# A change to a kernel

A Trainium2 kernel in raw Bass. Each change is traced through the code before it is run; then its result is given, and at the end why.

## The inputs

The reference program's inputs, by name, type and shape:

~~~text
L0_attn_x: float32 [8, 1024, 256]
L0_attn_W1: float32 [256, 1024]
L0_attn_b1: float32 [1024]
L0_attn_W2: float32 [256, 256]
L0_attn_b2: float32 [256]
L0_attn_gamma: float32 [256]
L0_attn_beta: float32 [256]
L0_ffn_ln1_g: float32 [256]
L0_ffn_ln1_b: float32 [256]
L0_ffn_w1: float32 [1024, 256]
L0_ffn_b1: float32 [1024]
L0_ffn_ln2_g: float32 [1024]
L0_ffn_ln2_b: float32 [1024]
L0_ffn_w2: float32 [256, 1024]
L0_ffn_b2: float32 [256]
~~~

## The kernel

This version passes the check below.

~~~python
import numpy as np
import concourse.bass as bass
from concourse import mybir
from contextlib import ExitStack
F32 = mybir.dt.float32
F32R = mybir.dt.float32r
BF16 = mybir.dt.bfloat16
ALU = mybir.AluOpType
ACT = mybir.ActivationFunctionType
P = 128
NB, SEQ, D = 8, 1024, 256
HEADS, DH = 16, 16
HID = 1024
EPS = 1e-5
DC = D // P
HC = HID // P
T = SEQ // P
HPC = P // DH
HALF = 512
NH = SEQ // HALF
PAIR = 2 * P
NP = T // 2
PARTS = 2
QROWS = PARTS * DH
TERMS = PARTS * QROWS
PAIRS = HEADS // 2
PPC = PAIRS // DC
BANK_PAIR = (0, 2, 1, 3)
GROUPS = DC * NH * 2 * T
PHASE = GROUPS // DC
RUN = 2 * T
ROUND = 1.5 * 2.0 ** 23
WROTE = 16 * PARTS
K_STACKED = 16 * 6
Q_STACKED = 16 * 4
ROUNDS = GROUPS // 2
WARM = (26, 8)
TABLE = (
    "zt.0",
    "zs.0 zt.1",
    "",
    "a.0",
    "zs.1",
    "a.1",
    "zs.2 zs.3 zt.2",
    "vs.1 a.2 zt.3",
    "a.3",
    "",
    "px y.1 u.1.1 u.1.0",
    "",
    "k.1.0 q.1.0 y.0",
    "",
    "u.0.0",
    "",
    "",
    "k.1.1",
    "q.1.1",
    "",
    "u.0.1 y.2",
    "f1.0.0",
    "",
    "f1.0.1 f1.1.0 f1.1.1 f1.2.0 f1.2.1 gelu.0 y.3 ln2.0 f1.3.0",
    "f1.3.1",
    "nrm2.0",
    "f1.4.0",
    "g.0.0",
    "g.0.1 f1.4.1",
    "",
    "f1.5.0 f2.0 f1.5.1",
    "gelu.1 f1.6.0 g.1.0 gelu.2 g.1.1 ln2.1 f1.6.1",
    "nrm2.1",
    "f2.1",
    "g.2.0 f1.7.0",
    "",
    "",
    "ln1 g.2.1 f1.7.1",
    "",
    "xn.0 ln2.2 f2.2",
    "g.3.0",
    "g.3.1 nrm2.2 xt.0",
    "xn.1 f2.3",
    "",
    "g.4.0 g.4.1",
    "xt.1",
    "xn.2 f2.4 xt.2",
    "",
    "k.0.0",
    "g.5.0",
    "g.5.1 gelu.3 v.0 xn.3 v.1",
    "f2.5",
    "ln2.3",
    "xt.3 v.2",
    "nrm2.3",
    "q.0.0 g.6.0",
    "",
    "k.0.1 g.6.1",
    "q.0.1",
    "f2.6",
    "g.7.0 v.3",
    "g.7.1",
    "",
    "vs.0 f2.7",
)
def parsed(row):
    return [(n.split(".")[0], *map(int, n.split(".")[1:])) for n in row.split()]
SLOTS = [parsed(row) for row in TABLE]
assert len(SLOTS) == GROUPS
OPENING = parsed("ln1 xn.0 xn.1 xt.0 xt.1 xn.2 k.0.0 q.0.0 xt.2 xn.3 v.0 xt.3 v.1 k.0.1 q.0.1 v.2 v.3 vs.0")
CLOSING = {25: parsed("zs.0 zt.0 zt.1"), 26: parsed("a.0"), 27: parsed("zs.1"), 28: parsed("a.1")}
POST = ("zt", "zs", "a")
def is_next(s):
    return s[0] in ("ln1", "xn", "xt", "v") or s[0] in ("k", "q", "vs") and s[1] == 0
FILLERS = ("zt", "a", "u", "f1", "g", "f2", "xt", "k", "q", "v")
ORDER = [s for g in range(GROUPS) for s in SLOTS[g]]
assert sorted(OPENING) == sorted(s for s in ORDER if is_next(s))
CLOSED = [s for n in sorted(CLOSING) for s in CLOSING[n]]
def steps_of(b, n):
    for g in (2 * n, 2 * n + 1):
        for s in SLOTS[g]:
            x = b + 1 if is_next(s) else b - 1 if s[0] in POST else b
            if 0 <= x < NB:
                yield x, s
    if b == NB - 1:
        for s in CLOSING.get(n, ()):
            yield b, s
REMAINING = [s for s in ORDER if s[0] in POST and s not in CLOSED]
SEQUENCE = ([(0, s) for s in OPENING] + [xs for b in range(NB) for n in range(ROUNDS) for xs in steps_of(b, n)]
            + [(NB - 1, s) for s in REMAINING])
PIECES = [xs for xs in SEQUENCE if xs[1][0] in FILLERS]
PLACE = {xs: n for n, xs in enumerate(PIECES)}
assert len(PLACE) == len(PIECES) and len(set(SEQUENCE)) == len(SEQUENCE) == NB * len(ORDER)
OPENED = sum(s[0] in FILLERS for s in OPENING)
assert not any(s[0] in FILLERS for n in range(2) for _, s in steps_of(0, n))
def in_order(*steps):
    places = [ORDER.index((n.split(".")[0], *map(int, n.split(".")[1:]))) for n in steps]
    assert places == sorted(places), steps
assert CLOSED.index(("a", 0)) < CLOSED.index(("zs", 1)) and min(CLOSING) >= 3 * RUN // 2 + 1
assert max(g for g in range(GROUPS) if {("f2", 3), ("f1", T - 1, 1)} & set(SLOTS[g])) < 2 * min(CLOSING)
in_order("a.0", "zs.2")
in_order("a.1", "zs.3")
in_order("a.3", "y.0", "f1.1.1", "y.3")
in_order("a.3", "px", "y.1", "ln1")
in_order("px", "y.2", "f1.5.1", "ln1", "xn.0")
in_order("px", "f2.0")
for _n in ("k.1.0", "q.1.0", "k.1.1", "q.1.1", "u.0.0", "u.0.1", "u.1.0", "u.1.1"):
    in_order("a.3", _n, "f1.0.0")
for _i in range(NP):
    in_order(f"y.{_i}", f"f1.{_i}.0")
    in_order(f"nrm2.{_i}", f"g.{2 * _i}.0", f"g.{2 * _i}.1", f"f2.{2 * _i}",
             f"g.{2 * _i + 1}.0", f"g.{2 * _i + 1}.1", f"f2.{2 * _i + 1}")
for _i in range(NP):
    in_order(f"g.{_i}.1", f"xt.{_i}")
in_order("vs.1", "f1.4.0")
in_order("g.5.1", "v.0")
Y_ORDER = [s[1] for s in ORDER if s[0] == "y"]
def bank_of(x, step):
    return PLACE[x, step] % 2
def turn_of(x, step):
    return PLACE[x, step] // 2 + 1
def hybrid_block_kernel(nc, x, W1, b1, b1c, W2, b2, gamc, betc, l1gc, l1bc, w1T, fb1, l2gc, l2bc, w2T, fb2, out):
    xv = x.rearrange("b (p t) d -> b p t d", p=P)
    ov = out.rearrange("b (p t) d -> b p t d", p=P)
    kd = [nc.dram_tensor(f"k_scratch{c}", [HPC, QROWS, SEQ], F32, kind="Internal").ap() for c in range(DC)]
    qd = [nc.dram_tensor(f"q_scratch{c}", [HPC, QROWS, SEQ], F32, kind="Internal").ap() for c in range(DC)]
    ctx = ExitStack()
    with ctx:
        top = [nc.sbuf_base + (-nc.sbuf_base) % 64]
        def at(name, shape, dt, offset):
            return nc.alloc_sbuf_tensor_at(name, shape, dt, offset=offset)
        def sb(name, shape, dt):
            offset = top[0]
            size = int(np.prod(shape[1:])) * (2 if dt == BF16 else 4)
            top[0] = offset + size + (-size) % 32
            return at(name, shape, dt, offset)
        QS = sb("QS", [P, PPC, SEQ], F32R)
        ks_at = top[0]
        KS = sb("KS", [P, PAIRS, SEQ], F32R)
        V = sb("V", [P, T, HEADS // 2, 3 * DH], F32)
        uz_at = top[0]
        uz = sb("uz", [P, DC, SEQ], F32)
        attn_at = top[0]
        attn = sb("attn", [P, 3, 4, HALF], F32)
        W1h = sb("W1h", [P, DC, 4 * D], F32R)
        W1l = sb("W1l", [P, DC, 4 * D], F32R)
        Wq1 = sb("Wq1", [P, DC, HID], F32R)
        Wq2 = sb("Wq2", [P, HC, D], F32R)
        W2h = sb("W2h", [P, DC, D], F32R)
        W2l = sb("W2l", [P, DC, D], F32R)
        vraw_at = top[0]
        vraw = sb("vraw", [P, T, D], F32)
        hid45 = at("hid45", [P, 2, HID], F32, vraw_at)
        hid67 = sb("hid67", [P, 2, HID], F32)
        xh_at = top[0]
        xp = sb("xp", [P, NP, 2, DC, PAIR], F32R)
        hid03 = at("hid03", [P, 4, HID], F32, xh_at)
        hT_at = top[0]
        yT = sb("yT", [P, 2, DC, PAIR], F32R)
        hg_at = top[0]
        hgh = sb("hgh", [P, 2, HALF], F32R)
        hgl = sb("hgl", [P, 2, HALF], F32R)
        part_at = top[0]
        part = sb("part", [P, T, D], F32)
        xin_at = top[0]
        xin = sb("xin", [P, T, D], F32)
        yX = at("yX", [P, NP - 2, 2, DC, PAIR], F32R, xin_at)
        fb1b = sb("fb1b", [P, HID], F32)
        kst = sb("kst", [P, PARTS, HALF], F32R)
        qst = sb("qst", [P, PARTS, HALF], F32R)
        normed = sb("normed", [P, 2, D], F32)
        tmp = sb("tmp", [P, HALF], F32)
        bvb = sb("bvb", [P, D], F32)
        cst = sb("cst", [P, D], F32)
        ident = sb("ident", [P, P], F32)
        b1s = sb("b1s", [P, 4 * DC], F32)
        gam = sb("gam", [P, DC], F32)
        bet = sb("bet", [P, DC], F32)
        l1g = sb("l1g", [P, DC], F32)
        l1b = sb("l1b", [P, DC], F32)
        l2g = sb("l2g", [P, HC], F32)
        l2b = sb("l2b", [P, HC], F32)
        epst = sb("epst", [P, 2 * T], F32)
        mhalf = sb("mhalf", [P, 2 * T], F32)
        st1 = sb("st1", [P, T, 6], F32)
        mv1 = sb("mv1", [P, T, 2], F32)
        rp1 = sb("rp1", [P, 2 * T], F32)
        rs1 = sb("rs1", [P, 2 * T], F32)
        rat = sb("rat", [P, T], F32)
        ratq = sb("ratq", [P, T], F32)
        st2 = sb("st2", [P, 2, 2, 6], F32)
        mv2 = sb("mv2", [P, 2, 2], F32)
        rp2 = sb("rp2", [P, 2], F32)
        rs2 = sb("rs2", [P, 2], F32)
        st3 = sb("st3", [P, 2, 6], F32)
        mv3 = sb("mv3", [P, T, 2], F32)
        rp3 = sb("rp3", [P, 2], F32)
        rs3 = sb("rs3", [P, T], F32)
        asum = sb("asum", [P, 2], F32)
        cm = sb("cm", [P, 2], F32)
        scl = sb("scl", [P, 2], F32)
        cq = sb("cq", [P, 2], F32)
        zX = at("zX", [P, 2, DC, PAIR], F32R, hg_at)
        w1raw = at("w1raw", [P, DC, 4 * D], F32, attn_at)
        wfraw = at("wfraw", [P, DC, HID], F32, ks_at + 4 * PPC * SEQ)
        wsraw = at("wsraw", [P, HC, D], F32, ks_at + 4 * PPC * SEQ + 4 * DC * HID)
        w2raw = at("w2raw", [P, DC * D], F32, hT_at)
        b2b = at("b2b", [P, D], F32, hT_at + 4 * DC * D)
        fb2b = at("fb2b", [P, D], F32, hT_at + 4 * (DC + 1) * D)
        bcasts = at("bcasts", [P, 2 * DC + HC, P], F32, uz_at)
        ones = at("ones", [P, P], F32, uz_at + 4 * (2 * DC + HC) * P)
        onesm = at("onesm", [P, P], F32, uz_at + 4 * (2 * DC + HC + 1) * P)
        junk = at("junk", [P, HC * D], F32, part_at)
        w2g = tmp
        SP = ctx.enter_context(nc.psum_tensor("scores", [P, 4, HALF], F32))
        OP = ctx.enter_context(nc.psum_tensor("outs", [P, 2, HALF], F32))
        FP = ctx.enter_context(nc.psum_tensor("fill", [P, 2, HALF], F32))
        def sem(name):
            return ctx.enter_context(nc.semaphore(name))
        s_w1 = sem("w1_loaded")
        s_w1s = sem("w1_split")
        s_b1 = sem("projection_biases_loaded")
        s_wf = sem("wf_loaded")
        s_ws = sem("ws_loaded")
        s_vec = sem("vectors_loaded")
        s_abs = sem("abs_summed")
        s_tot = sem("abs_total")
        s_ident = sem("identity_made")
        s_const = sem("pool_constants")
        s_ones = sem("ones_made")
        s_bc = sem("setup_operands")
        s_tern = sem("ternary_weights")
        s_cmm = sem("setup_products")
        s_setup = sem("setup_done")
        s_x = sem("x_loaded")
        s_norm = sem("normed_pair")
        s_mv1, s_rs1 = sem("input_moments"), sem("input_rstd")
        s_rat = sem("ratio_of_rstds")
        s_mv2, s_rs2 = sem("hidden_moments"), sem("hidden_rstd")
        s_mv3, s_rs3 = sem("z_moments"), sem("z_rstd")
        s_fill = [sem("filled0"), sem("filled1")]
        s_evac = [sem("evacuated0"), sem("evacuated1")]
        s_xh = sem("x_high_part")
        s_split = sem("qk_split")
        s_kw = sem("k_parts_written")
        s_qw = sem("q_parts_written")
        s_kst = [[[sem(f"k_stacked{c}_{h}_{o}") for o in range(2)] for h in range(NH)] for c in range(DC)]
        s_qst = [[sem(f"q_stacked{h}_{o}") for o in range(2)] for h in range(NH)]
        s_v = sem("v_ready")
        s_score = sem("scores_ready")
        s_silu = sem("attn_ready")
        s_av = sem("av_done")
        s_z = sem("z_ready")
        s_zs = sem("z_split")
        s_ht = sem("h_split")
        s_gelu = sem("gelu_done")
        s_hn = sem("hidden_normed")
        s_hg = sem("hidden_split")
        s_out = sem("out_written")
        block = ctx.enter_context(nc.Block())
        def wait_filled(eng, x, step):
            eng.wait_ge(s_fill[bank_of(x, step)], turn_of(x, step))
        def wait_evacuated(eng, x, step):
            eng.wait_ge(s_evac[bank_of(x, step)], turn_of(x, step))
        def y_of(i):
            return yT if i in (0, NP - 1) else yX[:, i - 1, :, :, :]
        def z_of(x, i):
            return (yT, yT, zX, yT)[i] if x == NB - 1 else (yT, zX, yT, zX)[i]
        def hid_pair(i):
            return hid03[:, 2 * i:2 * i + 2, :] if i < NP // 2 else (hid45, hid67)[i - NP // 2][:, :, :]
        def hid_of(t):
            return hid_pair(t // 2)[:, t % 2, :]
        def normed_of(x, i):
            return tmp[:, :].rearrange("p (j n) -> p j n", j=2) if (x, i) == (0, 1) else normed[:, :, :]
        def attn_of(g):
            return attn[:, 2 if g % 2 else g // 2 % 2, :, :]
        def last_opened(bank):
            return [s for s in OPENING if s[0] in FILLERS and bank_of(0, s) == bank][-1]
        @block.sync
        def _(sp):
            def load_x(b):
                for ts in (slice(0, T // 2), slice(T // 2, T)) if b == 0 else (slice(0, T),):
                    sp.dma_start(xin[:, ts, :], xv[b, :, ts, :]).then_inc(s_x, 16)
            def write_parts(x, c, h):
                if x and h == 0:
                    sp.wait_ge(s_score, 2 * GROUPS * (x - 1) + 2 * PHASE * (c + 1))
                cols = slice(h * HALF, (h + 1) * HALF)
                n = 2 * (NH * c + h)
                sp.wait_ge(s_split, 8 * x + n + 1)
                for r in range(PARTS):
                    sp.dma_start(kd[c][:, r * DH:(r + 1) * DH, cols], kst[:, r, :].bitcast(F32)).then_inc(s_kw, 16)
                sp.wait_ge(s_split, 8 * x + n + 2)
                for r in range(PARTS):
                    sp.dma_start(qd[c][:, r * DH:(r + 1) * DH, cols], qst[:, r, :].bitcast(F32)).then_inc(s_qw, 16)
            def load_k(x, c, h, o):
                sp.wait_ge(s_kw, 4 * WROTE * x + WROTE * (NH * c + h + 1))
                pairs = slice(c * PPC + o, (c + 1) * PPC, 2)
                cols = slice(h * HALF, (h + 1) * HALF)
                kv = kd[c].rearrange("(e w) r n -> e r w n", e=2)
                for e in range(2):
                    for at_row, first, rows in ((0, 0, QROWS), (QROWS, DH, DH), (QROWS + DH, 0, DH)):
                        sp.dma_start(KS[e * TERMS + at_row:e * TERMS + at_row + rows, pairs, cols].bitcast(F32),
                                     kv[e, first:first + rows, o::2, cols]).then_inc(s_kst[c][h][o], 16)
            def load_q(x, c, h, o):
                if x or c:
                    user = GROUPS * x if c else GROUPS * (x - 1) + PHASE
                    sp.wait_ge(s_score, 2 * (user + RUN * (h + 1)))
                sp.wait_ge(s_qw, 4 * WROTE * x + WROTE * (NH * c + h + 1))
                cols = slice(h * HALF, (h + 1) * HALF)
                qv = qd[c].rearrange("(e w) r n -> e r w n", e=2)
                for e in range(2):
                    for at_row in (0, QROWS):
                        sp.dma_start(QS[e * TERMS + at_row:e * TERMS + at_row + QROWS, o::2, cols].bitcast(F32),
                                     qv[e, :, o::2, cols]).then_inc(s_qst[h][o], 16)
            def store(x, i):
                wait_evacuated(sp, x, ("a", 2 * i + 1))
                ts = slice(i * T // 2, (i + 1) * T // 2)
                sp.dma_start(ov[x, :, ts, :], part[:, ts, :]).then_inc(s_out, 16)
            def body(b):
                if b:
                    for i in range(2):
                        store(b - 1, i)
                for h in range(NH):
                    write_parts(b, 1, h)
                    if b == 0 and h == 0:
                        sp.wait_ge(s_tern, 2)
                    for o in range(2):
                        load_k(b, 1, h, o)
                for h in range(NH):
                    for o in range(2):
                        load_q(b, 1, h, o)
                if b < NB - 1:
                    wait_evacuated(sp, b, ("f1", T - 3, 1))
                    load_x(b + 1)
                    for h in range(NH):
                        write_parts(b + 1, 0, h)
                        for o in range(2):
                            load_k(b + 1, 0, h, o)
                        for o in range(2):
                            load_q(b + 1, 0, h, o)
            load_x(0)
            sp.dma_start(w1raw[:, :, :], W1.rearrange("(c p) n -> p c n", p=P)).then_inc(s_w1, 16)
            sp.dma_start(b1s[:, :], b1c).then_inc(s_b1, 16)
            sp.dma_start(bvb[:, :], b1[D:2 * D].partition_broadcast(P)).then_inc(s_b1, 16)
            sp.dma_start(wfraw[:, :, :], w1T.rearrange("(c p) n -> p c n", p=P)).then_inc(s_wf, 16)
            sp.dma_start(wsraw[:, :, :], w2T.rearrange("(c p) n -> p c n", p=P)).then_inc(s_ws, 16)
            sp.dma_start(w2raw[:, :].rearrange("p (c n) -> p c n", c=DC), W2.rearrange("(c p) n -> p c n", p=P)).then_inc(s_vec, 16)
            for dst, src in ((gam, gamc), (bet, betc), (l1g, l1gc), (l1b, l1bc), (l2g, l2gc), (l2b, l2bc)):
                sp.dma_start(dst[:, :], src).then_inc(s_vec, 16)
            for dst, src in ((fb1b, fb1), (b2b, b2), (fb2b, fb2)):
                sp.dma_start(dst[:, :], src.partition_broadcast(P)).then_inc(s_vec, 16)
            for h in range(NH):
                write_parts(0, 0, h)
                for o in range(2):
                    load_k(0, 0, h, o)
                    if h or o:
                        load_q(0, 0, h, o)
            for b in range(NB):
                body(b)
            for i in range(2):
                store(NB - 1, i)
            sp.wait_ge(s_out, 32 * NB)
        @block.gpsimd
        def _(pool):
            nc.gpsimd.memset(ident[:, :], 0.0)
            nc.gpsimd.memset(epst[:, :], EPS).then_inc(s_const, 1)
            nc.gpsimd.memset(mhalf[:, :], -0.5).then_inc(s_const, 1)
            pool.drain()
            nc.gpsimd.affine_select(out=ident[:, :], in_=ident[:, :], compare_op=ALU.not_equal, fill=1.0,
                                    base=0, pattern=[[-1, P]], channel_multiplier=1).then_inc(s_ident, 1)
            nc.gpsimd.tensor_tensor(rs1[:, 0:T // 2], epst[:, 0:T // 2], mhalf[:, 0:T // 2], ALU.pow)
            def rsqrt(out_ap, in_ap, tmp_ap, n, done):
                nc.gpsimd.tensor_tensor(tmp_ap, in_ap, epst[:, 0:n], ALU.add)
                pool.drain()
                nc.gpsimd.tensor_tensor(out_ap, tmp_ap, mhalf[:, 0:n], ALU.pow).then_inc(done, 1)
            def input_rstd(b):
                for hf in range(2) if b == 0 else ():
                    ts = slice(hf * T // 2, (hf + 1) * T // 2)
                    pool.wait_ge(s_mv1, hf + 1)
                    nc.gpsimd.tensor_tensor(rp1[:, ts], mv1[:, ts, 1], epst[:, ts], ALU.add)
                    pool.drain()
                    nc.gpsimd.tensor_tensor(rs1[:, ts], rp1[:, ts], mhalf[:, ts], ALU.pow).then_inc(s_rs1, 1)
                if b:
                    pool.wait_ge(s_mv1, b + 2)
                if b:
                    nc.gpsimd.tensor_tensor(rp1[:, 0:T], mv1[:, :, 1], epst[:, 0:T], ALU.add)
                    pool.drain()
                    nc.gpsimd.tensor_tensor(rs1[:, 0:T], rp1[:, 0:T], mhalf[:, 0:T], ALU.pow).then_inc(s_rs1, 1)
                nc.gpsimd.tensor_tensor(rp1[:, T:2 * T], rp1[:, 0:T], epst[:, 0:T], ALU.mult)
                pool.drain()
                nc.gpsimd.tensor_tensor(rp1[:, T:2 * T], rp1[:, T:2 * T], mv1[:, :, 1], ALU.add)
                pool.drain()
                nc.gpsimd.tensor_tensor(rs1[:, T:2 * T], rp1[:, T:2 * T], mhalf[:, T:2 * T], ALU.pow)
                pool.drain()
                nc.gpsimd.tensor_tensor(rat[:, :], rs1[:, 0:T], rs1[:, T:2 * T], ALU.mult)
                pool.drain()
                nc.gpsimd.tensor_tensor(rat[:, :], rat[:, :], rp1[:, 0:T], ALU.mult).then_inc(s_rat, 1)
            def step(x, kind, *a):
                if kind in ("zt", "ln2", "ln1"):
                    pool.drain()
                if kind == "zt":
                    pool.wait_ge(s_mv3, NP * x + a[0] + 1)
                    rsqrt(rs3[:, 2 * a[0]:2 * a[0] + 2], mv3[:, 2 * a[0]:2 * a[0] + 2, 1], rp3[:, :], 2, s_rs3)
                elif kind == "ln2":
                    pool.wait_ge(s_mv2, NP * x + a[0] + 1)
                    rsqrt(rs2[:, :], mv2[:, :, 1], rp2[:, :], 2, s_rs2)
                elif kind == "ln1":
                    input_rstd(x)
            pool.wait_ge(s_const, 2)
            step(0, "ln1")
            nc.gpsimd.memset(V[:, :, :, :], 0.0).then_inc(s_const, 1)
            for b in range(NB):
                for n in range(ROUNDS):
                    for x, s in steps_of(b, n):
                        step(x, *s)
            for s in REMAINING:
                step(NB - 1, *s)
        @block.scalar
        def _(act):
            def silu_group(b, g):
                for hf in range(2):
                    act.wait_ge(s_score, 2 * GROUPS * b + 2 * g + hf + 1)
                    nc.scalar.activation(attn_of(g)[:, 2 * hf:2 * hf + 2, :], SP[:, 2 * hf:2 * hf + 2, :],
                                         ACT.Silu).then_inc(s_silu, 1)
            def project(x, step, out_ap, col):
                wait_filled(act, x, step)
                k = bank_of(x, step)
                nc.scalar.activation(out_ap, FP[:, k, :], ACT.Silu, bias=b1s[:, col:col + 1]).then_inc(s_evac[k], 1)
            def place_v(x, c):
                wait_evacuated(act, x, ("v", NP - 1))
                if x:
                    act.wait_ge(s_av, GROUPS * (x - 1) + PHASE * (c + 1))
                pairs = slice(c * HPC // 2, (c + 1) * HPC // 2)
                src = vraw[:, :, c * P:(c + 1) * P].rearrange("p t (j o d) -> p t j o d", o=2, d=DH)
                for o in range(2):
                    ins = nc.scalar.activation(V[:, :, pairs, 2 * o * DH:2 * o * DH + DH], src[:, :, :, o, :], ACT.Silu)
                ins.then_inc(s_v, 1)
            def step(x, kind, *a):
                me = (kind, *a)
                if kind == "xt":
                    wait_filled(act, x, me)
                    k, i = bank_of(x, me), a[0]
                    nc.scalar.activation(xp[:, i, 0, :, :],
                                         FP[:, k, :].rearrange("p (c n) -> p c n", c=DC), ACT.Copy).then_inc(s_xh, 1)
                elif kind in ("k", "q"):
                    c, h = a
                    dst, wrote = (kst, s_kw) if kind == "k" else (qst, s_qw)
                    if x or c or h:
                        act.wait_ge(wrote, WROTE * (4 * x + NH * c + h))
                    project(x, me, dst[:, 1, :].bitcast(F32), (3 if kind == "k" else 2) * DC + c)
                elif kind == "u":
                    c, h = a
                    project(x, me, uz[:, c, h * HALF:(h + 1) * HALF], c)
                elif kind == "vs":
                    place_v(x, a[0])
                elif kind == "gelu":
                    i = a[0]
                    wait_evacuated(act, x, ("f1", 2 * i + 1, 1))
                    rows = hid_pair(i)
                    nc.scalar.activation(rows, rows, ACT.Gelu).then_inc(s_gelu, 1)
            def body(b):
                for n in range(ROUNDS):
                    for g in (2 * n, 2 * n + 1):
                        silu_group(b, g)
                    for x, s in steps_of(b, n):
                        step(x, *s)
            def sum_of_abs(i):
                w, loaded = ((wfraw, s_wf), (wsraw, s_ws))[i]
                act.wait_ge(loaded, 16)
                if i:
                    act.wait_ge(s_abs, i)
                nc.scalar.activation(junk[:, :], w[:, :, :].rearrange("p c n -> p (c n)"), ACT.Abs,
                                     accum_out=asum[:, i:i + 1]).then_inc(s_abs, 1)
            def load_first_q():
                act.wait_ge(s_qw, WROTE)
                qv = qd[0].rearrange("(e w) r n -> e r w n", e=2)
                for e in range(2):
                    for at_row in (0, QROWS):
                        act.dma_start(QS[e * TERMS + at_row:e * TERMS + at_row + QROWS, 0::2, 0:HALF].bitcast(F32),
                                      qv[e, :, 0::2, 0:HALF]).then_inc(s_qst[0][0], 16)
            nc.scalar.preload_act_table(ACT.Silu)
            act.wait_ge(s_b1, 32)
            for s in OPENING:
                if s[0] == "vs":
                    act.wait_ge(s_const, 3)
                step(0, *s)
                if s == ("xt", NP - 1):
                    load_first_q()
                if s in (("v", 1), ("q", 0, 1)):
                    sum_of_abs(int(s[0] == "q"))
            for b in range(NB):
                body(b)
        @block.vector
        def _(dve):
            V_ = nc.vector
            def split_w1(part, half):
                cols = slice(half * 2 * D, (half + 1) * 2 * D)
                if part == 0:
                    dve.wait_ge(s_w1, 16)
                    V_.tensor_copy(W1h[:, :, cols], w1raw[:, :, cols])
                else:
                    dve.drain()
                    V_.tensor_tensor(W1l[:, :, cols], w1raw[:, :, cols], W1h[:, :, cols].bitcast(F32),
                                     ALU.subtract).then_inc(s_w1s, 1)
            def setup_broadcasts():
                V_.memset(onesm[:, :], 1.0 / D)
                dve.wait_ge(s_vec, 16 * 10)
                for c in range(DC):
                    cols = slice(c * D, (c + 1) * D)
                    V_.tensor_scalar(w2g[:, cols], w2raw[:, cols], gam[:, c:c + 1], None, ALU.mult)
                dve.wait_ge(s_ones, 1)
                for n in range(2 * DC + HC):
                    v = (bet[:, n:n + 1] if n < DC else l2b[:, n - DC:n - DC + 1] if n < DC + HC
                         else l1b[:, n - DC - HC:n - DC - HC + 1])
                    ins = V_.tensor_scalar(bcasts[:, n, :], ones[:, :], v, None, ALU.mult)
                ins.then_inc(s_bc, 1)
            def setup_scales():
                dve.wait_ge(s_tot, 1)
                V_.tensor_scalar(cm[:, :], OP[:, 1, 0:2], 1.0 / (D * HID), 1e-5, ALU.mult, ALU.max)
                dve.drain()
                V_.reciprocal(scl[:, :], cm[:, :])
                dve.drain()
                V_.reciprocal(cq[:, :], scl[:, :])
            def setup_ternary(raw, q, scale):
                dve.drain()
                V_.tensor_scalar(raw[:, :, :], raw[:, :, :], scale, 1.0, ALU.mult, ALU.min)
                dve.drain()
                V_.tensor_scalar(raw[:, :, :], raw[:, :, :], -1.0, ROUND, ALU.max, ALU.add)
                dve.drain()
                V_.tensor_scalar(q[:, :, :], raw[:, :, :], ROUND, None, ALU.subtract).then_inc(s_tern, 1)
            def setup_w2():
                dve.wait_ge(s_cmm, 1)
                for c in range(DC):
                    cols = slice(c * D, (c + 1) * D)
                    V_.tensor_tensor(w2g[:, cols], w2g[:, cols], FP[:, 0, 0:D], ALU.subtract)
                V_.tensor_tensor(cst[:, :], FP[:, 0, D:2 * D], b2b[:, :], ALU.add).then_inc(s_setup, 1)
                dve.drain()
                centred = w2g[:, :].rearrange("p (c n) -> p c n", c=DC)
                V_.tensor_copy(W2h[:, :, :], centred)
                dve.drain()
                V_.tensor_tensor(W2l[:, :, :], centred, W2h[:, :, :].bitcast(F32), ALU.subtract)
            def setup_hidden():
                dve.drain()
                dve.wait_ge(s_cmm, 2)
                V_.scalar_tensor_tensor(out=junk[:, 0:D], in0=FP[:, 1, 0:D], scalar=cq[:, 1:2], in1=fb2b[:, :],
                                        op0=ALU.mult, op1=ALU.add).then_inc(s_setup, 1)
                dve.drain()
                V_.tensor_tensor(cst[:, :], cst[:, :], junk[:, 0:D], ALU.add)
            def setup_input():
                for h in range(2):
                    cols = slice(h * HALF, (h + 1) * HALF)
                    dve.wait_ge(s_cmm, 3 + h)
                    V_.scalar_tensor_tensor(out=fb1b[:, cols], in0=FP[:, h, :], scalar=cq[:, 0:1], in1=fb1b[:, cols],
                                            op0=ALU.mult, op1=ALU.add).then_inc(s_setup, 1)
            def stats(rows, st, mv, done):
                for j, views in enumerate(rows):
                    for n, v in enumerate(views):
                        V_.bn_stats(st[:, j, n, :] if len(views) > 1 else st[:, j, :], v)
                dve.drain()
                for j, views in enumerate(rows):
                    src = st[:, j, :, :].rearrange("p a b -> p (a b)") if len(views) > 1 else st[:, j, :]
                    ins = V_.bn_aggr(mv[:, j, :], src)
                ins.then_inc(done, 1)
            def norm_pair(x, i):
                if i and (x, i) != (0, 1):
                    wait_filled(dve, x, ("xt", i - 1))
                for j in range(2):
                    t = 2 * i + j
                    ins = V_.tensor_scalar(normed_of(x, i)[:, j, :], xin[:, t, :], mv1[:, t, 0:1], rs1[:, t:t + 1],
                                           ALU.subtract, ALU.mult)
                ins.then_inc(s_norm, 1)
            def output(b, o):
                c, h = o // NH, o % NH
                dve.wait_ge(s_av, GROUPS * b + RUN * (o + 1))
                wait_evacuated(dve, b, ("u", c, h))
                z = uz[:, c, h * HALF:(h + 1) * HALF]
                V_.scalar_tensor_tensor(out=z, in0=OP[:, o % 2, :], scalar=1.0 / SEQ, in1=z,
                                        op0=ALU.mult, op1=ALU.mult).then_inc(s_z, 1)
            def step(x, kind, *a):
                dve.drain()
                me = (kind, *a)
                k = bank_of(x, me) if kind in FILLERS else None
                if kind == "zt":
                    i = a[0]
                    wait_filled(dve, x, me)
                    for j in range(2):
                        ins = V_.bn_stats(st3[:, j, :], FP[:, k, j * D:(j + 1) * D])
                    ins.then_inc(s_evac[k], 1)
                    dve.drain()
                    for j in range(2):
                        ins = V_.bn_aggr(mv3[:, 2 * i + j, :], st3[:, j, :])
                    ins.then_inc(s_mv3, 1)
                elif kind == "zs":
                    i = a[0]
                    z = uz[:, :, i * PAIR:(i + 1) * PAIR]
                    V_.tensor_copy(z_of(x, i)[:, 0, :, :], z)
                    dve.drain()
                    V_.tensor_tensor(z_of(x, i)[:, 1, :, :], z, z_of(x, i)[:, 0, :, :].bitcast(F32), ALU.subtract).then_inc(s_zs, 1)
                elif kind == "a":
                    i = a[0]
                    wait_filled(dve, x, me)
                    dve.wait_ge(s_rs3, NP * x + i + 1)
                    for j in range(2):
                        t = 2 * i + j
                        ins = V_.scalar_tensor_tensor(out=part[:, t, :], in0=FP[:, k, j * D:(j + 1) * D],
                                                      scalar=rs3[:, t:t + 1], in1=part[:, t, :],
                                                      op0=ALU.mult, op1=ALU.add)
                    ins.then_inc(s_evac[k], 1)
                elif kind == "px":
                    if x:
                        dve.wait_ge(s_out, 32 * x)
                    V_.tensor_tensor(part[:, :, :], xin[:, :, :],
                                     cst[:, :].unsqueeze(1).broadcast_to([P, T, D]), ALU.add)
                elif kind == "y":
                    i = a[0]
                    if i == 0:
                        dve.wait_ge(s_rat, x + 1)
                        V_.tensor_scalar(ratq[:, :], rat[:, :], cq[:, 0:1], None, ALU.mult)
                    y = tmp[:, :].rearrange("p (c n) -> p c n", c=DC)
                    V_.tensor_tensor(y, xp[:, i, 0, :, :].bitcast(F32), xp[:, i, 1, :, :].bitcast(F32), ALU.add)
                    dve.drain()
                    for c in range(DC):
                        V_.tensor_scalar(y[:, c, :], y[:, c, :], l1g[:, c:c + 1], None, ALU.mult)
                    dve.drain()
                    V_.tensor_copy(y_of(i)[:, 0, :, :], y)
                    dve.drain()
                    V_.tensor_tensor(y_of(i)[:, 1, :, :], y, y_of(i)[:, 0, :, :].bitcast(F32),
                                     ALU.subtract).then_inc(s_ht, 1)
                elif kind == "f1":
                    t, hf = a
                    if me == ("f1", T // 2, 0):
                        dve.wait_ge(s_v, 2 * x + 2)
                    wait_filled(dve, x, me)
                    cols = slice(hf * HALF, (hf + 1) * HALF)
                    V_.scalar_tensor_tensor(out=hid_of(t)[:, cols], in0=FP[:, k, :], scalar=ratq[:, t:t + 1],
                                            in1=fb1b[:, cols], op0=ALU.mult, op1=ALU.add).then_inc(s_evac[k], 1)
                elif kind == "ln2":
                    i = a[0]
                    dve.wait_ge(s_gelu, NP * x + i + 1)
                    stats([[hid_of(2 * i + j)[:, n * HALF:(n + 1) * HALF] for n in range(2)] for j in range(2)],
                          st2, mv2, s_mv2)
                elif kind == "nrm2":
                    i = a[0]
                    dve.wait_ge(s_rs2, NP * x + i + 1)
                    for j in range(2):
                        row = hid_of(2 * i + j)
                        ins = V_.tensor_scalar(row, row, mv2[:, j, 0:1], rs2[:, j:j + 1], ALU.subtract, ALU.mult)
                    ins.then_inc(s_hn, 1)
                elif kind == "g":
                    t, r = a
                    wait_filled(dve, x, me)
                    V_.tensor_tensor(tmp[:, :].rearrange("p (c n) -> p c n", n=P),
                                     FP[:, k, :].rearrange("p (c n) -> p c n", n=P),
                                     l2g[:, 4 * r:4 * r + 4].unsqueeze(2).broadcast_to([P, 4, P]),
                                     ALU.mult).then_inc(s_evac[k], 1)
                    dve.drain()
                    V_.tensor_copy(hgh[:, r, :], tmp[:, :])
                    dve.drain()
                    V_.tensor_tensor(hgl[:, r, :], tmp[:, :], hgh[:, r, :].bitcast(F32), ALU.subtract).then_inc(s_hg, 1)
                elif kind == "f2":
                    t = a[0]
                    wait_filled(dve, x, me)
                    V_.scalar_tensor_tensor(out=part[:, t, :], in0=FP[:, k, 0:D], scalar=cq[:, 1:2],
                                            in1=part[:, t, :], op0=ALU.mult, op1=ALU.add).then_inc(s_evac[k], 1)
                elif kind == "ln1":
                    if x == 0:
                        for hf in range(2):
                            dve.wait_ge(s_x, 16 * (hf + 1))
                            ts = range(hf * T // 2, (hf + 1) * T // 2)
                            stats([[xin[:, t, :]] for t in ts], st1[:, ts[0]:, :], mv1[:, ts[0]:, :], s_mv1)
                        return
                    dve.wait_ge(s_x, 16 * (x + 2))
                    stats([[xin[:, t, :]] for t in range(T)], st1, mv1, s_mv1)
                elif kind == "xn":
                    i = a[0]
                    if i == 0:
                        dve.wait_ge(s_rs1, x + 2 if x else 1)
                    elif i == NP // 2 and x == 0:
                        dve.wait_ge(s_rs1, 2)
                    norm_pair(x, i)
                elif kind == "xt":
                    i = a[0]
                    dve.wait_ge(s_xh, NP * x + i + 1)
                    V_.tensor_tensor(xp[:, i, 1, :, :], FP[:, k, :].rearrange("p (c n) -> p c n", c=DC),
                                     xp[:, i, 0, :, :].bitcast(F32), ALU.subtract).then_inc(s_evac[k], 1)
                elif kind in ("k", "q"):
                    c, h = a
                    dst = kst if kind == "k" else qst
                    wait_evacuated(dve, x, me)
                    V_.tensor_copy(dst[:, 0, :], dst[:, 1, :].bitcast(F32))
                    dve.drain()
                    V_.tensor_tensor(dst[:, 1, :], dst[:, 1, :].bitcast(F32), dst[:, 0, :].bitcast(F32),
                                     ALU.subtract).then_inc(s_split, 1)
                elif kind == "v":
                    i = a[0]
                    wait_filled(dve, x, me)
                    if i == 0 and x:
                        dve.wait_ge(s_v, 2 * x)
                    V_.tensor_tensor(vraw[:, 2 * i:2 * i + 2, :], FP[:, k, :].rearrange("p (t n) -> p t n", t=2),
                                     bvb[:, :].unsqueeze(1).broadcast_to([P, 2, D]), ALU.add).then_inc(s_evac[k], 1)
            def setup_step(g):
                if g == 0:
                    dve.drain()
                    setup_scales()
                    setup_broadcasts()
                    setup_ternary(wsraw, Wq2, scl[:, 1:2])
                elif g == 3:
                    setup_w2()
                    setup_ternary(wfraw, Wq1, scl[:, 0:1])
                elif g == 5:
                    setup_hidden()
                    setup_input()
            def body(b):
                for n in range(ROUNDS):
                    if n == 0 and b:
                        output(b - 1, DC * NH - 1)
                    elif n and 2 * n % RUN == 0:
                        output(b, 2 * n // RUN - 1)
                    if b == 0:
                        for g in (2 * n, 2 * n + 1):
                            setup_step(g)
                    for x, s in steps_of(b, n):
                        step(x, *s)
            V_.memset(ones[:, :], 1.0).then_inc(s_ones, 1)
            dve.wait_ge(s_b1, 32)
            for s in OPENING:
                step(0, *s)
                if s == ("xn", 1):
                    split_w1(0, 1)
                elif s == ("xt", 1):
                    split_w1(1, 1)
                elif s == ("xn", 2):
                    split_w1(0, 0)
                elif s == ("q", 0, 0):
                    split_w1(1, 0)
            for b in range(NB):
                body(b)
            output(NB - 1, DC * NH - 1)
            for s in REMAINING:
                step(NB - 1, *s)
        @block.tensor
        def _(pe):
            mm = nc.tensor.matmul
            def where(g):
                return g // PHASE, g // RUN % NH, g // T % 2, g % T
            def scores(b, g):
                c, h, o, t = where(g)
                if g % PHASE < RUN and t % 4 == 0:
                    pe.wait_ge(s_kst[c][t // 4][o], K_STACKED * (b + 1))
                if t == 0:
                    pe.wait_ge(s_qst[h][o], Q_STACKED * (DC * b + c + 1))
                for j in range(4):
                    if j % 2 == 0 and (b or g):
                        pe.wait_ge(s_silu, 2 * GROUPS * b + 2 * g + j // 2 - 1)
                    rows = slice(j % 2 * TERMS, (j % 2 + 1) * TERMS)
                    pair = c * PPC + j // 2 * 2 + o
                    ins = mm(SP[:, j, :], KS[rows, pair, t * P:(t + 1) * P], QS[rows, pair - c * PPC, h * HALF:(h + 1) * HALF],
                             start=True, stop=True)
                    if j % 2:
                        ins.then_inc(s_score, 1)
            def times_v(b, g, last=False):
                c, h, o, t = where(g)
                if g % PHASE == 0:
                    pe.wait_ge(s_v, 2 * b + c + 1)
                if g % RUN == 0 and (b or g >= 2 * RUN):
                    pe.wait_ge(s_z, DC * NH * b + g // RUN - 1)
                if last:
                    pe.wait_ge(s_silu, 2 * GROUPS * b + 2 * g + 2)
                for n, j in enumerate(BANK_PAIR):
                    ins = mm(OP[32 * j:32 * j + 32, g // RUN % 2, :], V[:, t, c * HPC // 2 + j, o * DH:o * DH + 2 * DH],
                             attn_of(g)[:, n, :], start=(o == 0 and t == 0), stop=(o == 1 and t == T - 1))
                ins.then_inc(s_av, 1)
            def warm_up(count):
                for _ in range(count):
                    mm(SP[:, 0, 0:P], ident[:, :], ident[:, :], start=True, stop=True)
            def step(x, kind, *a):
                me = (kind, *a)
                if kind not in FILLERS:
                    return
                k = bank_of(x, me)
                bank = FP[:, k, :]
                if 0 <= PLACE[x, me] - OPENED < 2:
                    pe.wait_ge(s_setup, 3 + k)
                if turn_of(x, me) > 1:
                    pe.wait_ge(s_evac[k], turn_of(x, me) - 1)
                passes = [(w, part, kc) for kc in range(DC) for w, part in ((W1h, 0), (W1h, 1), (W1l, 0))]
                if kind == "xt":
                    i = a[0]
                    pe.wait_ge(s_norm, NP * x + i + 1)
                    for c in range(DC):
                        for j in range(2):
                            ins = nc.tensor.transpose(bank[:, c * PAIR + j * P:c * PAIR + (j + 1) * P],
                                                      normed_of(x, i)[:, j, c * P:(c + 1) * P], ident[:, :])
                elif kind in ("k", "q", "u"):
                    c, h = a
                    if me == ("k", 0, h):
                        wait_evacuated(pe, x, ("xt", 2 * h + 1))
                    col = {"u": 0, "q": 2 * D, "k": 3 * D}[kind] + c * P
                    for n, (w, part, kc) in enumerate(passes):
                        ins = mm(bank.rearrange("p (i n) -> p i n", i=2), w[:, kc, col:col + P],
                                 xp[:, 2 * h:2 * h + 2, part, kc, :], start=n == 0, stop=n == len(passes) - 1)
                elif kind == "v":
                    i = a[0]
                    if PLACE[x, me] < PLACE[x, ("k", 0, i // 2)]:
                        wait_evacuated(pe, x, ("xt", i))
                    for j in range(2):
                        for n, (w, part, kc) in enumerate(passes):
                            ins = mm(bank[:, j * D:(j + 1) * D], xp[:, i, part, kc, j * P:(j + 1) * P],
                                     w[:, kc, D:2 * D], start=n == 0, stop=n == len(passes) - 1)
                elif kind == "f1":
                    t, hf = a
                    if t % 2 == 0 and hf == 0:
                        pe.wait_ge(s_ht, NP * x + Y_ORDER.index(t // 2) + 1)
                    passes = [(part, kc) for kc in range(DC) for part in range(2)]
                    for n, (part, kc) in enumerate(passes):
                        ins = mm(bank, y_of(t // 2)[:, part, kc, t % 2 * P:(t % 2 + 1) * P], Wq1[:, kc, hf * HALF:(hf + 1) * HALF],
                                 start=n == 0, stop=n == len(passes) - 1)
                elif kind == "g":
                    t, r = a
                    if t % 2 == 0 and r == 0:
                        pe.wait_ge(s_hn, NP * x + t // 2 + 1)
                    for n in range(4):
                        col = (4 * r + n) * P
                        ins = nc.tensor.transpose(bank[:, n * P:(n + 1) * P], hid_of(t)[:, col:col + P], ident[:, :])
                elif kind == "f2":
                    t = a[0]
                    passes = [(w, r, n) for r in range(2) for n in range(4) for w in (hgh, hgl)]
                    for i, (w, r, n) in enumerate(passes):
                        if i % 8 == 0:
                            pe.wait_ge(s_hg, 2 * T * x + 2 * t + r + 1)
                        ins = mm(bank[:, 0:D], w[:, r, n * P:(n + 1) * P], Wq2[:, 4 * r + n, :],
                                 start=i == 0, stop=i == len(passes) - 1)
                elif kind == "zt":
                    i = a[0]
                    if i % (NP // 2) == 0:
                        pe.wait_ge(s_z, DC * NH * x + (3 if i < NP // 2 else 4))
                    for j in range(2):
                        for c in range(DC):
                            toks = slice((2 * i + j) * P, (2 * i + j + 1) * P)
                            ins = nc.tensor.transpose(bank[:, j * D + c * P:j * D + (c + 1) * P], uz[:, c, toks], ident[:, :])
                elif kind == "a":
                    pe.wait_ge(s_zs, NP * x + a[0] + 1)
                    passes = [(w, part, c) for c in range(DC) for w, part in ((W2h, 0), (W2h, 1), (W2l, 0))]
                    for j in range(2):
                        for n, (w, part, c) in enumerate(passes):
                            ins = mm(bank[:, j * D:(j + 1) * D], z_of(x, a[0])[:, part, c, j * P:(j + 1) * P], w[:, c, :],
                                     start=n == 0, stop=n == len(passes) - 1)
                ins.then_inc(s_fill[k], 1)
            def setup_step(g):
                if g == 0:
                    pe.wait_ge(s_abs, 2)
                    pe.wait_ge(s_ones, 1)
                    mm(OP[:, 1, 0:2], ones[:, :], asum[:, :], start=True, stop=True).then_inc(s_tot, 1)
                elif g == 3:
                    pe.wait_ge(s_bc, 1)
                    wait_evacuated(pe, 0, last_opened(0))
                    for c in range(DC):
                        mm(FP[:, 0, 0:D], onesm[:, :], w2g[:, c * D:(c + 1) * D], start=c == 0, stop=c == DC - 1)
                    for c in range(DC):
                        ins = mm(FP[:, 0, D:2 * D], bcasts[:, c, :], w2raw[:, c * D:(c + 1) * D], start=c == 0, stop=c == DC - 1)
                    ins.then_inc(s_cmm, 1)
                elif g == 5:
                    pe.wait_ge(s_tern, 1)
                    wait_evacuated(pe, 0, last_opened(1))
                    for c in range(HC):
                        ins = mm(FP[:, 1, 0:D], bcasts[:, DC + c, :], Wq2[:, c, :].bitcast(F32), start=c == 0, stop=c == HC - 1)
                    ins.then_inc(s_cmm, 1)
                    pe.wait_ge(s_tern, 2)
                    for h in range(2):
                        pe.wait_ge(s_setup, 1 + h)
                        for c in range(DC):
                            ins = mm(FP[:, h, :], bcasts[:, DC + HC + c, :], Wq1[:, c, h * HALF:(h + 1) * HALF].bitcast(F32),
                                     start=c == 0, stop=c == DC - 1)
                        ins.then_inc(s_cmm, 1)
            def body(b):
                for n in range(ROUNDS):
                    scores(b, 2 * n)
                    for g in (2 * n - 2, 2 * n - 1):
                        if n:
                            times_v(b, g)
                        elif b:
                            times_v(b - 1, GROUPS + g)
                    scores(b, 2 * n + 1)
                    if b == 0:
                        for g in (2 * n, 2 * n + 1):
                            setup_step(g)
                    for x, s in steps_of(b, n):
                        step(x, *s)
            pe.wait_ge(s_ident, 1)
            warm_up(WARM[0])
            for s in OPENING:
                if s == ("k", 0, 0):
                    warm_up(WARM[1])
                    pe.wait_ge(s_w1s, 1)
                elif s == ("v", 0):
                    pe.wait_ge(s_w1s, 2)
                step(0, *s)
            for b in range(NB):
                body(b)
            for g in (GROUPS - 2, GROUPS - 1):
                times_v(NB - 1, g, last=True)
            for s in REMAINING:
                step(NB - 1, *s)
def kernel(L0_attn_x, L0_attn_W1, L0_attn_b1, L0_attn_W2, L0_attn_b2, L0_attn_gamma, L0_attn_beta,
           L0_ffn_ln1_g, L0_ffn_ln1_b, L0_ffn_w1, L0_ffn_b1, L0_ffn_ln2_g, L0_ffn_ln2_b, L0_ffn_w2, L0_ffn_b2):
    import numpy as _np
    import concourse.bacc as _bacc
    from concourse import mybir as _mybir
    from concourse.bass_utils import run_bass_kernel_spmd as _run
    def columns(v):
        return _np.ascontiguousarray(_np.asarray(v).reshape(-1, P).T)
    arrays = {
        "x": _np.ascontiguousarray(L0_attn_x),
        "W1": _np.ascontiguousarray(L0_attn_W1),
        "b1": _np.ascontiguousarray(L0_attn_b1),
        "b1c": columns(L0_attn_b1),
        "W2": _np.ascontiguousarray(L0_attn_W2),
        "b2": _np.ascontiguousarray(L0_attn_b2),
        "gamc": columns(L0_attn_gamma),
        "betc": columns(L0_attn_beta),
        "l1gc": columns(L0_ffn_ln1_g),
        "l1bc": columns(L0_ffn_ln1_b),
        "w1T": _np.ascontiguousarray(_np.asarray(L0_ffn_w1).T),
        "fb1": _np.ascontiguousarray(L0_ffn_b1),
        "l2gc": columns(L0_ffn_ln2_g),
        "l2bc": columns(L0_ffn_ln2_b),
        "w2T": _np.ascontiguousarray(_np.asarray(L0_ffn_w2).T),
        "fb2": _np.ascontiguousarray(L0_ffn_b2),
    }
    nc = _bacc.Bacc("TRN2", target_bir_lowering=False, num_devices=1)
    args = [nc.dram_tensor(f"in_{n}", a.shape, _mybir.dt.from_np(a.dtype), kind="ExternalInput").ap()
            for n, a in arrays.items()]
    out = nc.dram_tensor("out_dram", (NB, SEQ, D), _mybir.dt.float32, kind="ExternalOutput").ap()
    hybrid_block_kernel(nc, *args, out)
    r = _run(nc, [{f"in_{n}": a for n, a in arrays.items()}], core_ids=[0])
    return r.results[0]["out_dram"]
~~~

## The check

Each version is built for the chip and then run in the instruction-level simulator with its race detector on. The run must end, and the outputs must be finite and agree with the reference within bounds. A version can fail by a data race, a semaphore race, a deadlock, NaN or inf, wrong values, a read of memory that it has not written, or a refusal by the build. The simulator fills memory that was never written with NaN and refuses most reads of bytes that still belong to an earlier tile. The race detector takes semaphore waits and drains, with what follows from them, as order. Queue order serves between TensorE's matmuls and transposes, except in the row-tile case below; on another engine it does not order a compute instruction's write after an earlier compute instruction's read, whatever the distance. It also counts as data races, when nothing orders them, two engines on one PSUM bank and 32-partition quadrant, reads included; two matmuls from different row tiles of one tiling mode into one bank and quadrant; and two Pool instructions in which different Q7 cores both read or both write the same 16 partitions, the cores being counted from each operand's start partition. A wait on an engine's compute instruction covers its earlier compute instructions. Most reads of SBUF or PSUM bytes last written under another tensor's name are refused, padding included.

## Change 1, to the kernel above

~~~diff
--- before.py
+++ after.py
@@ -444,9 +444,9 @@
                     rsqrt(rs2[:, :], mv2[:, :, 1], rp2[:, :], 2, s_rs2)
                 elif kind == "ln1":
                     input_rstd(x)
-            pool.wait_ge(s_const, 2)
+            nc.gpsimd.memset(V[:, :, :, :], 0.0).then_inc(s_const, 1)
+            pool.wait_ge(s_const, 3)
             step(0, "ln1")
-            nc.gpsimd.memset(V[:, :, :, :], 0.0).then_inc(s_const, 1)
             for b in range(NB):
                 for n in range(ROUNDS):
                     for x, s in steps_of(b, n):
@@ -522,7 +522,7 @@
                 if s[0] == "vs":
                     act.wait_ge(s_const, 3)
                 step(0, *s)
-                if s == ("xt", NP - 1):
+                if s == ("xt", NP // 2):
                     load_first_q()
                 if s in (("v", 1), ("q", 0, 1)):
                     sum_of_abs(int(s[0] == "q"))
@@ -760,8 +760,9 @@
                     for x, s in steps_of(b, n):
                         step(x, *s)
             V_.memset(ones[:, :], 1.0).then_inc(s_ones, 1)
-            dve.wait_ge(s_b1, 32)
             for s in OPENING:
+                if s == ("v", 0):
+                    dve.wait_ge(s_b1, 32)
                 step(0, *s)
                 if s == ("xn", 1):
                     split_w1(0, 1)
~~~

### Trace

1. The diff, hunk by hunk.
- Pool: the V memset, with its s_const increment, moves ahead of `step(0, "ln1")`, and the Pool wait becomes `s_const` 3.
- Scalar: `load_first_q()` moves from after xt.3 to after ("xt", NP // 2), which is xt.2. It touches s_qw, qd[0], QS and s_qst[0][0].
- Vector: `dve.wait_ge(s_b1, 32)` moves from before OPENING to just before v.0. It guards bvb.

2. Can Pool wait for ever on 3? Its own increments are epst (1), mhalf (2) and V (3), all issued before the wait. None needs another engine. The last two pass through one Pool queue and the values are only reached together, so Pool's wait and ACT's wait at vs.0 are each met by one set of increments. This closes.

3. Does the early memset hit live bytes? V comes from `sb` with its own range. KS takes 8*1024*4 = 32768 bytes per partition; wfraw starts at 16384 and holds 8192, and wsraw starts at 24576 and ends at 32768, exactly at the end of KS. The aliases of uz and attn lie after V. V is untouched.

4. Neighbours of the memset. Before it stands the warm-up pow writing rs1[:, 0:4], after a drain that covers epst and mhalf. `input_rstd` writes rs1[:, 0:4] again; the wait on the memset's increment covers the earlier pow, and a drain stands between the rp1 add and the pow too. All operands start at partition 0, so each core keeps its own 16 partitions. After input_rstd the former neighbour was the memset; now the next Pool compute is an ln2, zt or ln1 step, and `if kind in ("zt", "ln2", "ln1"): pool.drain()` precedes each one.

5. What did ACT's s_const 3 wait formerly cover? It also covered input_rstd(0). Does anything lean on that? DVE rewrites mv1 at ln1(1), slot 37, while Pool read mv1 in input_rstd(0). DVE's y.0, slot 12, has `dve.wait_ge(s_rat, x + 1)`, and s_rat comes from Pool's last instruction, after the drains. The rs1 readers wait on s_rs1. V's zero lanes still reach PE through s_const 3 on ACT and then s_v. No order is lost.

6. load_first_q. OPENING runs ln1, xn.0, xn.1, xt.0, xt.1, xn.2, k.0.0, q.0.0, xt.2, xn.3, v.0, xt.3. ACT now blocks after xt.2 on `act.wait_ge(s_qw, WROTE)`, WROTE = 32. SP must write the two q parts, needing s_split 2. DVE gives s_split 1 at k.0.0 and 2 at q.0.0, whose ACT parts are already issued. Before them DVE runs xn.2 and `split_w1(0, 0)`, needing s_rs1, PE's fill of xt.1 and s_w1, and the two splits need ACT's earlier evacuations. SP's k writes come first and need s_split 1. No cycle.

7. Can other increments meet s_qw 32? The third q write needs ACT's q.0.1, which is after this wait in ACT's order. Exactly two DMAs of 16 meet it. The four loads give s_qst[0][0] = 64 = Q_STACKED; SP skips h = o = 0, and its later load_q(0,1,0,0) waits for s_score. The QS destination has had no writer or reader. Next overwriting of qd[0] columns 0:512 is write_parts(1,0,0), behind s_score 64, by which time PE has waited on s_qst. This closes.

8. The moved s_b1 wait. Which DVE instruction before v.0 reads bvb or b1s? ln1 reads xin; xn reads xin, mv1, rs1; xt reads FP and xp; k and q read kst and qst after ACT, and ACT keeps its own `act.wait_ge(s_b1, 32)`; split_w1(0, ...) waits on s_w1. The first reader of bvb is v.0, just behind the wait. ("v", 0) occurs in OPENING, so the wait is issued.

9. Does removing the early wait expose ln1? `dve.wait_ge(s_x, 16 * (hf + 1))` reads s_x at 16 while both halves of x may be in flight. The Trainium skill warns that two DMAs sharing one semaphore may fill a count between them. Formerly s_b1 32 came first, but s_b1 is raised by different DMAs, and the same skill's DMA page says one DMA's completion does not order another's. So that wait never guaranteed xin. If the detector counts one queue's increments in issue order, the first x DMA meets 16 alone, with or without s_b1; if it does not, s_b1 would not have repaired it. The only gap is a detector that credits s_b1 with covering the earlier x loads yet doubts the s_x order. That is a residual risk.

10. Weighing. The Pool, scalar and bvb moves close at drains, s_rat, s_split and the relocated wait. The riskiest new access is DVE's first bn_stats on xin with no s_b1 wait before it; `dve.wait_ge(s_x, 16 * (hf + 1))` covers it. The forecast is a pass, with a semaphore race on s_x as the leading alternative.

Verdict before the run: it passes the check (chance of passing: 86 in 100).

### Result

The version failed with a semaphore race.

~~~text
SemaphoreRace: DVE (I-4174) waits for semaphore $115 x_loaded >= 16, which can be met by SP (I-120) (incremented it to 16) and also by SP (I-121) (incremented it to 32): on hardware the wait may pass after either.
~~~

## Trying a fix

The message says that DVE's wait for `x_loaded` >= 16 can be met by SP's I-120, which raised it to 16, or by I-121, which raised it to 32. These are the two half loads that `load_x(0)` issues, both with `.then_inc(s_x, 16)`. No wait stands between them, and each may complete first or supply part of the count. Change 1 moved `dve.wait_ge(s_b1, 32)` behind `ln1`; that wait, on later SP loads, likely made the check take both halves as landed. Step 9 dismissed this as a residual risk. A repair can let `hf` 0 recognise its own half. A semaphore for the first half does so and leaves the bias wait at `v.0`. `s_x` then counts one load less, so the later wait becomes `16 * (x + 1)`.

~~~diff
--- before.py
+++ after.py
@@ -272,4 +272,5 @@
         s_setup = sem("setup_done")
         s_x = sem("x_loaded")
+        s_x0 = sem("x_first_half_loaded")
         s_norm = sem("normed_pair")
         s_mv1, s_rs1 = sem("input_moments"), sem("input_rstd")
@@ -319,5 +320,6 @@
             def load_x(b):
                 for ts in (slice(0, T // 2), slice(T // 2, T)) if b == 0 else (slice(0, T),):
-                    sp.dma_start(xin[:, ts, :], xv[b, :, ts, :]).then_inc(s_x, 16)
+                    done = s_x0 if b == 0 and ts.start == 0 else s_x
+                    sp.dma_start(xin[:, ts, :], xv[b, :, ts, :]).then_inc(done, 16)
             def write_parts(x, c, h):
                 if x and h == 0:
@@ -704,9 +706,9 @@
                     if x == 0:
                         for hf in range(2):
-                            dve.wait_ge(s_x, 16 * (hf + 1))
+                            dve.wait_ge(s_x if hf else s_x0, 16)
                             ts = range(hf * T // 2, (hf + 1) * T // 2)
                             stats([[xin[:, t, :]] for t in ts], st1[:, ts[0]:, :], mv1[:, ts[0]:, :], s_mv1)
                         return
-                    dve.wait_ge(s_x, 16 * (x + 2))
+                    dve.wait_ge(s_x, 16 * (x + 1))
                     stats([[xin[:, t, :]] for t in range(T)], st1, mv1, s_mv1)
                 elif kind == "xn":
~~~

Each half of batch 0 now meets its own wait for 16. For batch `x`, `s_x` reaches `16 * (x + 1)`: one second half plus `x` whole loads. The load of batch 1 follows an `f1` evacuation that DVE makes after both first waits, and later loads follow the preceding `ln1` in the same way. One more semaphore stays below the 256 on the core, of which some are reserved. The remaining risk is another access that had leaned on the early `s_b1` wait; the traced readers each have a wait. Chance of passing: 91 in 100.

The patched version passed the check.

The run confirms that the split semaphore and the lowered later count pass the check together; the patched version was not run on a chip. The patch cures the fault: `hf` 0 waits for the first half by itself. It costs one semaphore and gives up none of the change, so `ln1` still starts without waiting for the biases, and the second half's load may still overlap the first half's statistics.

## Why change 1 failed

The rule that decides the case: another DMA's increment that a wait did not count, and that no earlier wait covered, is safe only when it is ordered after the wait, or after the increments that the wait counted. The second half's increment was ordered after neither. The Trainium skill's DMA page gives the hardware side: with two DMAs in flight on one semaphore, the later one's early engine completions can fill the count.

Before the change, DVE first waited for both bias loads, which SP issues after both x loads. On a chip that wait likely protected `xin` too, since each engine's semaphore increment lands after its earlier writes and these 128-partition transfers use all 16 engines. Without it `bn_stats` could read `xin` before it had landed; this was not run.

The trace in hindsight. Step 9 went wrong. It quoted the right wait and the right warning, then reasoned: "If the detector counts one queue's increments in issue order, the first x DMA meets 16 alone". That was assumed; the printed loop puts two unordered DMAs on `s_x`.

It also claimed that the `s_b1` wait "never guaranteed xin". Both `s_b1` DMAs follow `load_x(0)` in SP's order and, like it, use all 16 engines, so the moved wait likely counted as order for the pair, and "s_b1 would not have repaired it" likely fails with the claim. On a chip the claim overlooks the strongly ordered increments of DMAs spread over all 16 engines.

The case it called "The only gap", a detector that credits `s_b1` yet doubts the `s_x` order, fits the failing run and the pass of the patched version, which leaves the bias wait where the change put it. Step 10 then wrongly said that `dve.wait_ge(s_x, 16 * (hf + 1))` covers the first read of `xin`. Steps 6 to 8 hold in what decides them: for example, `s_qst[0][0]` does receive 4 × 16 = 64.

To carry over. When a wait is delayed or removed, check which later waits on other semaphores relied on it. Where two DMAs in flight share a semaphore, a wait for only the first one's count needs the second increment to be ordered after that wait or after the first increment; otherwise an earlier wait can cover both DMAs, the wait can take the total of both, or each can have its own semaphore.
